# A change to a kernel

A Trainium2 kernel in Tile. Each change is traced through the code before it is run; then its result is given, and at the end why.

## The inputs

From the reference program:

~~~python
kernel_name = 'mk_adj_resnorm_d2_adj_1024_38a92d'
def setup_inputs(seed: int = 0):
    np.random.seed(seed)
    _w = jnp.asarray
    def _rec_inputs():
        import jax
        import jax.numpy as jnp
        _gk = jax.random.key(seed)
        x = -0.0003929 + 0.9999 * jax.random.normal(jax.random.fold_in(_gk, 1), (32, 512, 1024), jnp.float32)
        _w = (1.0 + jnp.arange(512, dtype=jnp.float32)) ** -0.5
        _w = _w / _w.mean()
        _pij = jnp.clip(0.0625 * _w[:, None] * _w[None, :], 0.0, 1.0)
        _a = jax.random.uniform(jax.random.fold_in(_gk, 2), (512, 512)) < _pij
        _a = jnp.logical_or(_a, jnp.swapaxes(_a, -1, -2))
        _a = jnp.logical_or(_a, jnp.eye(512, dtype=bool))
        _af = _a.astype(jnp.float32)
        _af = _af * jax.random.uniform(jax.random.fold_in(_gk, 3), (512, 512), jnp.float32, 0.05, 0.198159)
        adj = _af
        return x, adj
    x, adj = _rec_inputs()
    def _L0_gnn_setup():
        import jax, jax.numpy as jnp
        import numpy as np
        NEG_SLOPE = 0.01
        key = jax.random.key(seed)
        k1, k2, k3, k4, k5 = jax.random.split(key, 5)
        B, C, N, O = (32, 512, 1024, 512)
        x = jax.random.normal(k1, (B, C, N), dtype=jnp.float32)
        wq = jax.random.normal(k2, (C,), dtype=jnp.float32) * (1.0 / np.sqrt(C))
        wk = jax.random.normal(k3, (C,), dtype=jnp.float32) * (1.0 / np.sqrt(C))
        wm = jax.random.normal(k4, (O, C), dtype=jnp.float32) * (1.0 / np.sqrt(C))
        bm = jax.random.normal(k5, (O,), dtype=jnp.float32) * 0.01
        return {'x': x, 'wq': wq, 'wk': wk, 'wm': wm, 'bm': bm}
    _L0_gnn_all = _L0_gnn_setup()
    _L0_gnn_in = {k: v for k, v in _L0_gnn_all.items() if k in ('wq', 'wk', 'bm', )}
    del _L0_gnn_all
    def _L1_gnn_setup():
        import jax, jax.numpy as jnp
        import numpy as np
        DIM = 199
        K_HOP = 3
        def _khop_support(n, k):
            A = np.eye(n, dtype=np.float64)
            idx = np.arange(n)
            A[idx, (idx + 1) % n] = 1.0
            A[(idx + 1) % n, idx] = 1.0
            S = np.linalg.matrix_power(A, k)
            return (S > 0).astype(np.float32)
        key = jax.random.key(seed)
        kx, kk = jax.random.split(key)
        batch, n, f = (256, DIM, 1024)
        x = jax.random.normal(kx, (batch, n, f), dtype=jnp.float32)
        support = jnp.asarray(_khop_support(n, K_HOP))
        limit = float(np.sqrt(6.0 / (n + n)))
        kernel = jax.random.uniform(kk, (n, n), minval=-limit, maxval=limit, dtype=jnp.float32)
        bias = jnp.zeros((f,), dtype=jnp.float32)
        return {'x': x, 'support': support, 'kernel': kernel, 'bias': bias}
    _L1_gnn_all = _L1_gnn_setup()
    _L1_gnn_in = {k: v for k, v in _L1_gnn_all.items() if k in ('bias', )}
    del _L1_gnn_all
    return {
        "x": x,
        "adj": adj,
        "L0_gnn_wq": _L0_gnn_in["wq"],
        "L0_gnn_wk": _L0_gnn_in["wk"],
        "L0_gnn_bm": _L0_gnn_in["bm"],
        "L1_gnn_bias": _L1_gnn_in["bias"],
    }
~~~

## The kernel

This version passes the check below. Parts that the changes do not touch are left out, as marked.

~~~python
from contextlib import ExitStack
import concourse.bass as bass
import concourse.tile as tile
from concourse import mybir
from concourse.masks import make_identity
from concourse._compat import with_exitstack
F32 = mybir.dt.float32
BF16 = mybir.dt.bfloat16
I8 = mybir.dt.int8
U32 = mybir.dt.uint32
AF = mybir.ActivationFunctionType
ALU = mybir.AluOpType
AX = mybir.AxisListType
NEG_SLOPE = 0.01
EPS = 1e-5
# ... lines 16 to 28 left out
):
    nc = tc.nc
    P = 128
    B, C, N = x.shape
    CT = C // P
    NT = N // P
    H = 512
# ... lines 36 to 41 stand in the diff
    NB = N // R + 1
    LAST = N - (NB - 1) * R
# ... lines 44 to 55 stand in the diff
    mhalf = const.tile([P, 1], F32, name="mhalf")
    nc.vector.memset(mhalf, -0.5)
    adj_sb = const.tile([P, CT, C], F32, name="adj_sb")
    nc.sync.dma_start(out=adj_sb, in_=adj.rearrange("(r p) c -> p r c", p=P))
    xall = const.tile([P, 3, CT, N], F32, name="x")
    yall = const.tile([P, CT, N], F32, name="y")
    vall = const.tile([P, CT, N], F32, name="v")
    vec = vall[0 : 3 * CT, CT - 1, 0:P]
    for i, a in enumerate((wq, wk, bm)):
        nc.scalar.dma_start(
# ... lines 66 to 72 stand in the diff
        p0 = half * G
        nc.gpsimd.affine_select(
            out=tri[p0 : p0 + G, 0, :], in_=tri[p0 : p0 + G, 0, :], pattern=[[-2, G]],
            compare_op=ALU.is_ge, fill=0.0, base=half * RH, channel_multiplier=1,
        )
# ... lines 78 to 82 left out
    for row, i in ((0, 0), (G, 1)):
# ... lines 84 to 91 left out
    nc.vector.tensor_scalar(nel, el, -1.0, None, ALU.mult)
    first = const.tile([P, 2 * N - P], BF16, name="first")
    nc.vector.memset(first, TINY)
    nc.gpsimd.affine_select(
        out=first, in_=first, pattern=[[-1, 2 * N - P]], compare_op=ALU.is_ge,
# ... lines 97 to 103 stand in the diff
    for row in (0, G):
        nc.vector.memset(zs[row : row + 1, :, C + 1 : ZW], 0.0)
    xs, vs = {}, {}
    for b in range(B):
        xs[b] = xall[:, b % 3]
        vs[b] = vall if b < B - 2 else xall[:, (b - 1) % 3]
    def load(b, ct):
        nc.sync.dma_start(out=xs[b][:, ct, :], in_=x[b, ct * P : (ct + 1) * P, :])
# ... lines 112 to 160 stand in the diff
        nc.vector.tensor_tensor(a21, a11, a21, ALU.subtract)
    quarters = {
        "A11": a11, "A12": a12, "A22": a22,
        "S1": ws[:, 0], "S2": ws[:, 1], "S3": a21, "S4": ws[:, 2],
    }
    lq = const.tile([P, 2 * NB * G], F32, name="lq")
    lw = lq.rearrange("p (k g) -> p k g", g=G)
    rows = const.tile([P, NT, 3 * ZW], F32, name="rows")
    info = {}
    ranks = {}
    due = {}
    us = {}
    ops = {}
    zps = {}
    tabs = {}
    tds = {}
# ... lines 177 to 218 stand in the diff
        nc.vector.tensor_reduce(qmax, mx[:, 0:P], AX.X, ALU.max)
        nc.vector.tensor_scalar(bw, nel, qmax, None, ALU.mult)
        if to == "v":
            qs = vall[:, b, :]
            nc.scalar.copy(qs, qb)
            qb = qs
# ... lines 225 to 227 left out
        td = tdb[b % 2]
        rank = single.tile([P, NT], F32, name=f"rank_{b}", tag="rank")
        ranki = single.tile([P, NT], U32, name=f"ranki_{b}", tag="ranki")
        sgn = single.tile([P, NT], F32, name=f"sgn_{b}", tag="sgn")
        ranks[b] = (rank, ranki)
        tds[b] = td
# ... lines 234 to 245 stand in the diff
            )
        if turned is None:
            turned = some
        if not turned:
            return
        n0, n1 = turned[0], turned[-1] + 1
        nc.vector.tensor_scalar(ranki[:, n0:n1], rank[:, n0:n1], 3.0, None, ALU.mult)
    def send(b, nt):
        td, ranki = tds[b], ranks[b][1]
        sc = nc.gpsimd.indirect_dma_start(
            out=td[:, :],
            out_offset=bass.IndirectOffsetOnAxis(ap=ranki[:, nt : nt + 1], axis=0),
            in_=zrow[:, nt, :],
            in_offset=None,
            bounds_check=3 * N - 3,
            oob_is_err=False,
        )
        tc.declare_no_dep(sc.ins, group=f"sc_{b}", reason="ranks are distinct")
# ... lines 264 to 270 stand in the diff
    def share(b):
        qs, kc, sgn, qmax = info[b]
        half = single.tile([P, NT], U32, name=f"half_{b}", tag="half")
        nc.vector.tensor_scalar(half, sgn, -0.25, 0.25 * N - 0.25, ALU.mult, ALU.add)
        idx = single.tile([P, NT], U32, name=f"idx_{b}", tag="idx")
        nc.vector.tensor_scalar(idx, half, 2.0, None, ALU.mult)
        t = single.tile([P, 2, NT], F32, name=f"tk_{b}", tag="tk")
        nc.vector.tensor_scalar(t[:, 0, :], kc, qmax, 0.0, ALU.add, ALU.min)
        nc.vector.tensor_scalar(t[:, 1, :], kc, qmax, 0.0, ALU.add, ALU.max)
        tl = single.tile([P, NT], F32, name=f"tl_{b}", tag="tl")
        nc.vector.scalar_tensor_tensor(tl, t[:, 0, :], NEG_SLOPE, t[:, 1, :], ALU.mult, ALU.add)
        ac = single.tile([P, NT, 3], F32, name=f"ac_{b}", tag="ac")
        nc.scalar.activation(ac[:, :, 1], t[:, 0, :], AF.Exp, scale=1.0 - NEG_SLOPE)
        nc.scalar.activation(ac[:, :, 2], t[:, 1, :], AF.Exp, scale=NEG_SLOPE - 1.0)
        info[b] = (idx, ac, kc, tl)
    def fetch(b):
        zd = tds[b].rearrange("(s u) c -> s u c", u=3)
        full = zd[0 : (NB - 1) * R, 0, :].rearrange("(j q p) c -> q p j c", q=2, p=RH)
        for half in range(2):
# ... lines 290 to 301 stand in the diff
        bw = bws[b]
        if part == 0:
            w = single.tile([P, 2, NB], F32, name=f"w_{b}", tag="w")
            tabs[b] = w
        w = tabs[b]
        some = ((NB - 2, NB), (0, 2)) if part == 0 else ((0, NB - 2), (2, NB))
        for i, (j0, j1) in enumerate(some):
            nc.scalar.activation(
                w[:, i, j0:j1], zs[:, j0:j1, 0], AF.Exp,
                bias=bw[:, i : i + 1], scale=el[:, i : i + 1],
            )
        for i, (j0, j1) in enumerate(some):
            if part == 1:
                j0, j1 = max(j0, 1), min(j1, NB - 1)
            k = j0 - 1 if i == 0 else NB - 1 + j0
            by.tensor_tensor(
                lw[:, k : k + j1 - j0],
                tri[:, i, :].unsqueeze(1).to_broadcast([P, j1 - j0, G]),
                w[:, i, j0:j1].unsqueeze(2).to_broadcast([P, j1 - j0, G]),
                ALU.mult,
            )
        if part == 1:
            ends = w.rearrange("p i j -> p (i j)")[:, 0 : 2 * NB : 2 * NB - 1]
# ... lines 325 to 353 stand in the diff
        nc.gpsimd.indirect_dma_start(
            out=rows[:, mt, :],
            out_offset=None,
            in_=tds[b].rearrange("(s u) c -> s (u c)", u=3),
            in_offset=bass.IndirectOffsetOnAxis(ap=idx[:, mt : mt + 1], axis=0),
            bounds_check=N,
            oob_is_err=False,
        )
    def own(b, k0=0, k1=NT):
        idx, ac, kc, tl = info[b]
# ... lines 364 to 374 left out
    def norm(b, k0=0, k1=NT):
        idx, ac, kc, tl = info[b]
# ... lines 377 to 385 left out
    def shares(b, k0=0, k1=NT):
        own(b, k0, k1)
        norm(b, k0, k1)
    def scale(b, some):
        g, ra = mixes[b]
        for k in some:
            u = g[:, k, 1, 1 : C + 1]
            nc.scalar.activation(u, u, AF.Copy, scale=ra[:, k, 1:2])
    def gain(b, some):
        g, ra = mixes[b]
        for i in (2, 0):
            for k in some:
                u = g[:, k, 1, 1 : C + 1]
                nc.vector.scalar_tensor_tensor(
                    u, g[:, k, i, 1 : C + 1], ra[:, k, i : i + 1], u, ALU.mult, ALU.add
                )
        for k in some:
            us.setdefault(b, []).append(g[:, k, 1, 1 : C + 1])
    def stats(key, t):
        who = "_".join(str(i) for i in key)
# ... lines 406 to 417 stand in the diff
    def shift(*key):
        t, mv, rs = due[key]
        nb = small.tile([P, 1], F32, name="nb_" + "_".join(str(i) for i in key), tag="nb")
        nc.vector.scalar_tensor_tensor(nb, mv[:, 0:1], -1.0, rs, ALU.mult, ALU.mult)
        due[key].append(nb)
    def apply(*key, by=None):
        t, mv, rs, nb = due.pop(key)
        if by is None:
# ... lines 426 to 452 stand in the diff
        "T3": y1[:, :, hi], "T4": y1[:, :, lo],
    }
    def part(b, name):
        if name in parts:
# ... lines 457 to 462 left out
    def sums(b, *some):
        for name in some:
            of, less = {
                "T1": ("Y12", "Y11"), "T2": ("Y22", "T1"), "T3": ("Y22", "Y12"), "T4": ("Y21", "T2"),
            }[name]
            nc.vector.tensor_tensor(part(b, name), part(b, of), part(b, less), ALU.subtract)
# ... lines 469 to 477 stand in the diff
                    part(b, y)[:, a, :], start=first and a == 0, stop=a == CT // 2 - 1,
                    skip_group_check=not first,
# ... lines 480 to 494 stand in the diff
        what = {
            "p1": ("A", "u", lo, False), "p5": ("B", "v", hi, False), "u2": ("A", "u", hi, False),
# ... lines 497 to 503 stand in the diff
    def roots(b, *some):
        for mt in some:
            root(1, b, mt)
    def ready(b, *some):
        for mt in some:
            shift(1, b, mt)
        for mt in some:
            apply(1, b, mt)
# ... lines 512 to 525 stand in the diff
            elif i % 2:
                read(names[i // 2])
            if i == 2:
                sums(b, "T3")
# ... lines 530 to 532 left out
    def last(b):
        parted = {}
        def half(mt, h):
            if mt not in parted:
                parted[mt] = small.tile([P, NH, 6], F32, name=f"st_1_{b}_{mt}", tag="st")
# ... lines 538 to 544 stand in the diff
        def done(mt):
            shift(1, b, mt)
            t, mv, rs, nb = due.pop((1, b, mt))
            nc.scalar.activation(t[:, lo], t[:, lo], AF.Identity, bias=nb, scale=rs)
            nc.vector.tensor_scalar(t[:, hi], t[:, hi], rs, nb, ALU.mult, ALU.add)
            for some in (lo, hi):
                nc.sync.dma_start(out=out[b, mt * P : (mt + 1) * P, some], in_=t[:, some])
        def after(i):
# ... lines 553 to 562 left out
            if i in (12, 13):
                whole(i - 10)
            if i == 12:
                ready(b, 0, 1)
        rest(b, after)
# ... lines 568 to 707 stand in the diff
        weigh(1, 1)
        gain(0, (0, 1))
        table(1, 2)
        gain(0, (2, 3))
        table(1, 3)
        peak(2)
        shares(0, NT // 2, NT)
        scale(0, range(NT // 2, NT))
# ... lines 716 to 793 stand in the diff
        s, mid, old = B - 2, B - 1, B - 3
        weigh(mid, 0, by=nc.gpsimd)
        for mt in range(NT // 2, NT):
            pick(s, mt)
        stats1(old, 0, 1)
        table(mid, 0, by=nc.vector)
        roots(old, 0, 1)
        table(mid, 1, by=nc.vector)
        weigh(mid, 1)
        table(mid, 2, by=nc.vector)
        stats1(old, 2)
        ready(old, 0)
        table(mid, 3, by=nc.vector)
# ... lines 807 to 809 left out
        table(mid, 4, by=nc.vector)
# ... lines 811 to 814 left out
        table(mid, 5)
        ready(old, 3)
        share(mid)
        gain(s, (4, 5))
        scale(s, (6, 7))
# ... lines 820 to 836 stand in the diff
            if i in (3, 9):
                k = (i - 3) * 2 // 3
                shares(mid, k, k + NT // 2)
                scale(mid, range(k, k + NT // 2))
            if i in (5, 7):
                gain(mid, (i - 5, i - 4))
            if i == 9:
# ... lines 844 to 855 stand in the diff
        opening()
        for s in range(1, B - 2):
            slot(s)
        end()
# ... lines 860 to 873 left out
    for i, (shape, dtype) in enumerate(_OUTS):
# ... lines 875 to 881 left out
~~~

## The check

Each version is built for the chip and then run in the instruction-level simulator with its race detector on. The run must end, and the outputs must be finite and agree with the reference within bounds. A version can fail by a data race, a semaphore race, a deadlock, NaN or inf, wrong values, a read of memory that it has not written, or a refusal by the build. The simulator fills memory that was never written with NaN and refuses most reads of bytes that still belong to an earlier tile. Tile gives a tile its slot at its first write; tiles of one tag take their slots in the order in which the code first writes them, while other ready work may be reordered; a deadlock over slots is found when the kernel is built.

## Change 1, to the kernel above

~~~diff
--- before.py
+++ after.py
@@ -36,6 +36,8 @@
     NH = N // H
     CE = C // 2 + 1
     ZW = C + 2
+    ZB = ZW + 1
+    SC = 32.0
     G = P // 2
     RH = 60
     R = 2 * RH
@@ -44,12 +46,10 @@
     TL = 48
     NS = 2 * ((NB - 1) * RH + TL)
     const = ctx.enter_context(tc.tile_pool(name="const", bufs=1))
-    tpool = ctx.enter_context(tc.tile_pool(name="tpool", bufs=3))
-    junk = ctx.enter_context(tc.tile_pool(name="junk", bufs=1))
+    tpool = ctx.enter_context(tc.tile_pool(name="tpool", bufs=2))
     small = ctx.enter_context(tc.tile_pool(name="small", bufs=3))
     single = ctx.enter_context(tc.tile_pool(name="single", bufs=1))
-    ps_mm = ctx.enter_context(tc.tile_pool(name="ps_mm", bufs=3, space=bass.MemoryType.PSUM))
-    ps_t = ctx.enter_context(tc.tile_pool(name="ps_t", bufs=1, space=bass.MemoryType.PSUM))
+    ps = ctx.enter_context(tc.tile_pool(name="ps", bufs=1, space=bass.MemoryType.PSUM))
     dram = ctx.enter_context(tc.tile_pool(name="dram", bufs=1, space=bass.MemoryType.DRAM))
     ident = const.tile([P, P], F32, name="ident")
     make_identity(nc, ident)
@@ -66,7 +66,10 @@
             out=vec[i * CT : (i + 1) * CT, :], in_=a.rearrange("(t p) -> t p", p=P)
         )
     nbm = const.tile([P, CT], F32, name="nbm")
-    bias_bc = const.tile([P, N], F32, name="bias_bc")
+    seeds = const.tile([P, 2, H], BF16, name="seeds")
+    nc.vector.memset(seeds, 0.0)
+    ones = const.tile([P, 1], BF16, name="ones")
+    nc.vector.memset(ones, 1.0)
     tri = const.tile([P, 2, G], F32, name="tri")
     nc.vector.memset(tri, 1.0)
     for half in range(2):
@@ -97,7 +100,7 @@
         fill=0.0, base=N - P - 1, channel_multiplier=1,
     )
     zrow = const.tile([P, NT, ZW], F32, name="zrow")
-    zs = const.tile([P, NB, ZW], F32, name="zs")
+    zs = const.tile([P, NB, ZB], F32, name="zs")
     nc.vector.memset(zs, 0.0)
     nc.vector.memset(zs[:, :, 0:1], FAR)
     nc.vector.memset(zs[:, :, C + 1 : ZW], 1.0)
@@ -112,49 +115,68 @@
     for b in range(3):
         for ct in range(CT):
             load(b, ct)
-        if b == 0:
-            nc.sync.dma_start(out=bias_bc, in_=bias.partition_broadcast(P))
+        if b == 1:
+            nc.sync.dma_start(out=yall[:, 0], in_=bias.partition_broadcast(P))
     tdb = [dram.tile([3 * NS, ZW], F32, name=f"td{i}", tag=f"td{i}") for i in range(2)]
     for td in tdb:
         nc.sync.dma_start(
-            out=td.rearrange("(s u) c -> s u c", u=3)[N:NS, 0, :], in_=zs[P + N - NS : P, 0, :]
+            out=td.rearrange("(s u) c -> s u c", u=3)[N:NS, 0, :], in_=zs[P + N - NS : P, 0, 0:ZW]
         )
         odd = td.rearrange("(s w u) c -> s w (u c)", w=2, u=3)
         for r in range(0, NS // 2, P):
             n = min(P, NS // 2 - r)
             nc.sync.dma_start(
-                out=odd[r : r + n, 1, ZW : 3 * ZW],
-                in_=zs[0:n, 0:2, :].rearrange("p j c -> p (j c)"),
-            )
-    wmT = const.tile([P, CT, ZW], F32, name="wmT")
+                out=odd[r : r + n, 0, ZW : 3 * ZW].rearrange("p (j c) -> p j c", j=2)[:, :, 0:1],
+                in_=zs[0:n, 0:2, 1:2],
+            )
+            nc.sync.dma_start(
+                out=odd[r : r + n, 1, ZW : 3 * ZW].rearrange("p (j c) -> p j c", j=2),
+                in_=zs[0:n, 0:2, 0:ZW],
+            )
+    wb = const.tile([P, 7, CT // 2, CE], F32, name="wb")
     w1 = adj_sb
+    left, right = slice(0, CE), slice(CE, ZW)
+    def bank(tag, shape, name):
+        return ps.tile(shape, F32, name=name, tag=tag)
     def turn_weights():
-        pt = ps_t.tile([P, N], F32, name="pt_v", tag="t")
+        pt = bank("T", [P, N], "pt_v")
         nc.tensor.transpose(pt[:, 0 : 3 * CT], vec, ident[0 : 3 * CT, 0 : 3 * CT])
-        nc.vector.tensor_copy(wmT[:, :, 0], pt[:, 0:CT])
-        nc.vector.tensor_copy(wmT[:, :, C + 1], pt[:, CT : 2 * CT])
+        for i in range(2):
+            nc.vector.tensor_copy(wb[:, 2 * i + 1, :, 0], pt[:, 2 * i : 2 * i + 2])
+            nc.vector.tensor_copy(wb[:, 2 * i, :, CE - 1], pt[:, CT + 2 * i : CT + 2 * i + 2])
         nc.vector.tensor_scalar(nbm, pt[:, 2 * CT : 3 * CT], -1.0, None, ALU.mult)
-        for ct in range(CT):
-            pt = ps_mm.tile([P, C], F32, name=f"pt_{ct}", tag="mm")
+        for ct in (2, 3, 0, 1):
+            pt = bank("ABCT"[ct], [P, C], f"pt_{ct}")
             for ot in range(CT):
                 nc.tensor.transpose(
                     pt[:, ot * P : (ot + 1) * P], adj_sb[:, ot, ct * P : (ct + 1) * P], ident
                 )
-            if ct % 2:
-                nc.scalar.copy(wmT[:, ct, 1 : C + 1], pt)
-            else:
-                nc.vector.tensor_copy(wmT[:, ct, 1 : C + 1], pt)
+            i = 2 * (ct // 2)
+            nc.vector.tensor_copy(wb[:, i, ct % 2, 0 : CE - 1], pt[:, C // 2 : C])
+            nc.scalar.copy(wb[:, i + 1, ct % 2, 1:CE], pt[:, 0 : C // 2])
+        for to, of, less in ((4, 1, 0), (5, 3, 4), (6, 2, 5), (1, 3, 1)):
+            nc.vector.tensor_tensor(wb[:, to], wb[:, of], wb[:, less], ALU.subtract)
+    def seed_bias():
+        part = yall[:, 1, 0:H].bitcast(BF16)
+        b0 = yall[:, 0]
+        nc.vector.tensor_tensor(b0[:, H:N], b0[:, H:N], b0[:, 0:H], ALU.subtract)
+        for i, row in enumerate((0, 32, 64)):
+            nc.vector.tensor_copy(part, b0)
+            nc.vector.tensor_copy(
+                seeds[row : row + 1].rearrange("p h c -> p (h c)"), part[row : row + 1]
+            )
+            if i < 2:
+                nc.vector.tensor_tensor(b0, b0, part, ALU.subtract)
     lo, hi = slice(0, H), slice(H, N)
     C2 = C // 2
     ws = const.tile([P, 3, CT // 2, C2], F32, name="ws")
     a11, a12 = w1[:, 0 : CT // 2, 0:C2], w1[:, CT // 2 : CT, 0:C2]
     a21, a22 = w1[:, 0 : CT // 2, C2:C], w1[:, CT // 2 : CT, C2:C]
     def square_weights():
-        nc.vector.tensor_tensor(w1, adj_sb, adj_sb, ALU.mult)
+        nc.vector.scalar_tensor_tensor(w1, adj_sb, SC, adj_sb, ALU.mult, ALU.mult)
         for ct in range(CT):
-            nc.vector.tensor_tensor(
-                w1[:, ct, ct * P : (ct + 1) * P], w1[:, ct, ct * P : (ct + 1) * P], ident, ALU.add
-            )
+            w = w1[:, ct, ct * P : (ct + 1) * P]
+            nc.vector.scalar_tensor_tensor(w, ident, SC, w, ALU.mult, ALU.add)
         nc.vector.tensor_tensor(ws[:, 0], a21, a22, ALU.add)
         nc.vector.tensor_tensor(ws[:, 1], ws[:, 0], a11, ALU.subtract)
         nc.vector.tensor_tensor(ws[:, 2], a12, ws[:, 1], ALU.subtract)
@@ -177,42 +199,82 @@
     mixes = {}
     bws = {}
     qbs = {}
+    junks = {}
     tops = {}
-    def keep(b, nt):
-        nc.scalar.copy(
-            zrow[:, nt, :].rearrange("p (h c) -> p h c", h=2), zps.pop((b, nt))[:, :, 0:CE]
-        )
-    def project(b, nt, part, kept=True):
+    halves = {
+        "P1": ("A11", 0, "A"), "P2": ("A12", 2, "C"), "P3": ("S4", 3, "B"), "P4": ("A22", 6, "A"),
+        "P5": ("S1", 4, "B"), "P6": ("S2", 5, "A"), "P7": ("S3", 1, "A"),
+    }
+    order = [
+        (g, f"P{p}", i)
+        for g, p in (
+            (0, 2), (0, 1), (0, 5), (0, 6), (0, 3), (0, 7), (1, 2), (0, 4),
+            (1, 5), (1, 1), (1, 3), (1, 6), (1, 7), (1, 4),
+        )
+        for i in range(2)
+    ]
+    NP = len(order)
+    Q = 2 * P
+    def side(b, g, name):
         xb = xs[b]
-        if part == 0:
-            zps[b, nt] = ps_mm.tile([P, 2, H], F32, name=f"zp_{b}_{nt}", tag="mm")
-        zp = zps[b, nt]
-        for ct in range(part * CT // 2, (part + 1) * CT // 2):
-            for h in range(2):
+        if name[0] == "A":
+            c, n = (int(i) - 1 for i in name[1:])
+            n, c = c, n
+            return xb[:, 2 * c : 2 * c + 2, n * H + g * Q : n * H + (g + 1) * Q]
+        i = int(name[1]) - 1
+        if g == 1 and b > 2:
+            return rows[:, i, :].rearrange("p (u c) -> p u c", u=3)[:, 0:3:2, 0:Q]
+        of = vall if g == 1 else yall
+        return of[:, 2:4, i * Q : (i + 1) * Q]
+    def mix(b, g, *some, by=nc.vector):
+        for i in some:
+            of, op, more = {
+                1: ("A21", ALU.add, "A22"), 2: ("S1", ALU.subtract, "A11"),
+                3: ("A11", ALU.subtract, "A21"), 4: ("A12", ALU.subtract, "S2"),
+            }[i]
+            by.tensor_tensor(side(b, g, f"S{i}"), side(b, g, of), side(b, g, more), op)
+    def project(b, i, j=None):
+        for g, name, m in order[i : i + 1 if j is None else j]:
+            a, w, at = halves[name]
+            first = name in ("P1", "P2", "P5")
+            if first and m == 0:
+                zps[g, at] = bank(at, [P, 2, H], f"zp_{at}_{b}_{g}")
+            for c in range(2):
                 nc.tensor.matmul(
-                    zp[:, h, 0:CE],
-                    xb[:, ct, nt * P : (nt + 1) * P],
-                    wmT[:, ct, h * CE : (h + 1) * CE],
-                    start=(ct == 0),
-                    stop=(ct == CT - 1),
+                    zps[g, at][:, m, 0:CE],
+                    side(b, g, a)[:, c, m * P : (m + 1) * P],
+                    wb[:, w, c, :],
+                    start=first and c == 0,
+                    stop=c == 1,
+                    skip_group_check=not first,
                 )
-        if part == 1 and kept:
-            keep(b, nt)
+    def keep(b, g, *some):
+        for what in some:
+            at, half, n, seen = {
+                "p1": ("A", right, 0, False), "p5": ("B", left, 4, False),
+                "u2": ("A", left, 0, False), "11": ("C", right, 0, True),
+                "12": ("B", left, 0, True), "22": ("A", left, 4, True), "21": ("A", right, 4, False),
+            }[what]
+            to = zrow[:, n + 2 * g : n + 2 * g + 2, half]
+            of = zps[g, at][:, :, 0:CE]
+            if seen:
+                nc.vector.tensor_tensor(to, of, to, ALU.add)
+            else:
+                nc.scalar.copy(to, of)
     def peak(b):
         tops[b] = small.tile([P, 1], F32, name=f"q8_{b}", tag="q8")
         nc.vector.tensor_reduce(tops[b], zrow[:, :, 0], AX.X, ALU.max)
-        kc = small.tile([P, NT], F32, name=f"kc_{b}", tag="kc")
-        nc.vector.tensor_copy(kc, zrow[:, :, C + 1])
+        info[b] = small.tile([P, NT], F32, name=f"kc_{b}", tag="kc")
+    def ends(b):
+        nc.vector.tensor_copy(info[b][1], zrow[:, :, C + 1])
         nc.vector.memset(zrow[:, :, C + 1], 1.0)
-        info[b] = kc
     def spread(b, to="lq"):
-        pool, tag = (ps_mm, "mm") if to == "v" else (ps_t, "t")
-        qb = pool.tile([P, N], F32, name=f"qb_{b}", tag=tag)
+        qb = bank("B" if to == "v" else "T", [P, N], f"qb_{b}")
         for nt in range(NT):
             nc.tensor.transpose(
                 qb[:, nt * P : (nt + 1) * P], zrow[:, nt, 0:1].to_broadcast([P, P]), ident
             )
-        mx = ps_mm.tile([P, N], F32, name=f"mx_{b}", tag="mm")
+        mx = bank("C", [P, N], f"mx_{b}")
         nc.tensor.transpose(mx[:, 0:P], tops.pop(b).to_broadcast([P, P]), ident)
         qmax = small.tile([P, 1], F32, name=f"qmax_{b}", tag="qmax")
         bw = small.tile([P, 2], F32, name=f"bw_{b}", tag="bw")
@@ -234,12 +296,14 @@
         bws[b] = bw
         info[b] = (qs, info[b], sgn, qmax)
         qbs[b] = qb
+        junk = yall[:, 1] if b < 2 else tpool.tile([P, ZW], F32, name=f"junk_{b}", tag="ts")
+        junks[b] = junk.bitcast(I8)
     def place(b, *some, turned=None):
         rank, ranki = ranks[b]
         qs = qbs[b]
         for nt in some:
             o = N - P - nt * P
-            lt = junk.tile([P, N], I8, name=f"lt_{b}_{nt}", tag="lt")
+            lt = junks[b][:, 0:N]
             nc.vector.scalar_tensor_tensor(
                 lt, qs, zrow[:, nt, 0:1], first[:, o : o + N],
                 ALU.subtract, ALU.is_lt, accum_out=rank[:, nt : nt + 1],
@@ -264,7 +328,7 @@
         tc.add_to_no_dep_group(f"sc_{b}", sc.ins)
     def count(b, nt):
         qs, kc, sgn, qmax = info[b]
-        sg = junk.tile([P, N], I8, name=f"sg_{b}_{nt}", tag="sg")
+        sg = junks[b][:, N : 2 * N]
         nc.scalar.activation(
             sg, qs, AF.Sign, bias=kc[:, nt : nt + 1], accum_out=sgn[:, nt : nt + 1]
         )
@@ -290,12 +354,12 @@
             r = (NB - 1) * R + half * RH
             n = min(RH, N - r)
             nc.sync.dma_start(
-                out=zs[half * G + 1 : half * G + 1 + n, NB - 1, :], in_=zd[r : r + n, 0, :]
+                out=zs[half * G + 1 : half * G + 1 + n, NB - 1, 0:ZW], in_=zd[r : r + n, 0, :]
             )
         for j0, j1 in ((0, 2), (NB - 2, NB - 1), (2, NB - 2)):
             for half in range(2):
                 nc.sync.dma_start(
-                    out=zs[half * G + 1 : half * G + 1 + RH, j0:j1, :],
+                    out=zs[half * G + 1 : half * G + 1 + RH, j0:j1, 0:ZW],
                     in_=full[half, :, j0:j1, :],
                 )
     def weigh(b, part, by=nc.vector):
@@ -325,29 +389,35 @@
             nc.vector.tensor_tensor(
                 lw[:, 2 * NB - 2 :], tri, ends.unsqueeze(2).to_broadcast([P, 2, G]), ALU.mult
             )
-    def table(b, step, by=nc.gpsimd, pool=ps_t):
+    def table(b, step, by=nc.gpsimd, on=None, at="T"):
         td = tds[b].rearrange("(s w u) c -> s w u c", w=2, u=3)
-        tp = pool.tile([P, 2, H], F32, name=f"tp_{b}_{step}", tag="t" if pool is ps_t else "mm")
+        tp = bank(at, [P, 2, H], f"tp_{b}_{step}")
         js = (NB - 1 - step, step)
         ks = (js[0] - 1 if js[0] else 2 * NB - 2, 2 * NB - 1 if js[1] == NB - 1 else NB - 1 + js[1])
         for h in range(2):
             for i, j in enumerate(js):
                 nc.tensor.matmul(
                     tp[i * G : (i + 1) * G, h, 0:CE], lw[:, ks[i], :],
-                    zs[:, j, h * CE : (h + 1) * CE], start=True, stop=True,
+                    zs[:, j, 1 + h * CE : 1 + (h + 1) * CE], start=True, stop=True,
                 )
-        ts = tpool.tile([P, ZW], F32, name=f"ts_{b}_{step}", tag="ts")
+        if step < NB // 2:
+            ts = tpool.tile([P, ZW], F32, name=f"ts_{b}_{step}", tag="ts")
+        else:
+            ts = zs[:, NB - 1 - step if step < NB - 1 else NB // 2 + 1, 1:ZB]
         nc.scalar.copy(ts.rearrange("p (h c) -> p h c", h=2), tp[:, :, 0:CE])
         for i, j in enumerate(js):
             to = j - 1 + 2 * i
             if 0 <= to < NB and i == 0:
-                by.tensor_copy(zs[0:1, to, 1:ZW], ts[0:1, 1:ZW])
+                by.tensor_copy(zs[0:1, to, 1:ZW], ts[0:1, 0 : ZW - 1])
+            elif 0 <= to < NB and on is not None:
+                on.tensor_copy(zs[G : G + 1, to, 1:ZW], ts[G : G + 1, 0 : ZW - 1])
             elif 0 <= to < NB:
-                nc.scalar.copy(zs[G : G + 1, to, 1:ZW], ts[G : G + 1, 1:ZW])
+                nc.scalar.copy(zs[G : G + 1, to, 1:ZW], ts[G : G + 1, 0 : ZW - 1])
         for i, j in enumerate(js):
             n = RH if j < NB - 1 else TL
             nc.sync.dma_start(
-                out=td[j * RH : j * RH + n, 0, 1 + i, :], in_=ts[i * G + 1 : i * G + 1 + n, :]
+                out=td[j * RH : j * RH + n, 0, 1 + i, 1:ZW],
+                in_=ts[i * G + 1 : i * G + 1 + n, 0 : ZW - 1],
             )
     def pick(b, mt):
         idx = info[b][0]
@@ -406,12 +476,12 @@
         st = small.tile([P, NH, 6], F32, name=f"st_{who}", tag="st")
         for h in range(NH):
             nc.vector.bn_stats(st[:, h, :], t[:, h * H : (h + 1) * H])
-        mv = small.tile([P, 2], F32, name=f"mv_{who}", tag="mv")
+        mv = small.tile([P, 2], F32, name=f"mv_{who}", tag="mv", bufs=4)
         nc.vector.bn_aggr(mv, st)
         due[key] = [t, mv]
     def root(*key):
         mv = due[key][1]
-        rs = small.tile([P, 1], F32, name="rs_" + "_".join(str(i) for i in key), tag="rs")
+        rs = small.tile([P, 1], F32, name="rs_" + "_".join(str(i) for i in key), tag="rs", bufs=4)
         nc.gpsimd.tensor_scalar(rs, mv[:, 1:2], EPS, None, ALU.add)
         nc.gpsimd.tensor_tensor(rs, rs, mhalf, ALU.pow)
         due[key].append(rs)
@@ -426,27 +496,36 @@
             nc.scalar.activation(t, t, AF.Identity, bias=nb, scale=rs)
         else:
             by.tensor_scalar(t, t, rs, nb, ALU.mult, ALU.add)
-    def turn(b, ot, pool=ps_mm):
+    def turn(b, ot, at="C"):
         ub = us[b]
-        op = pool.tile([P, N], F32, name=f"op_{b}_{ot}", tag="mm" if pool is ps_mm else "t")
+        op = bank(at, [P, N], f"op_{b}_{ot}")
         for mt in range(NT):
             nc.tensor.transpose(
                 op[:, mt * P : (mt + 1) * P], ub[mt][:, ot * P : (ot + 1) * P], ident
             )
         tops[b, ot] = op
     def add(b, ot):
+        sm = small.tile([P, 1], F32, name=f"sm_{b}_{ot}", tag="sm", bufs=2)
         nc.vector.scalar_tensor_tensor(
-            yall[:, ot], tops.pop((b, ot)), nbm[:, ot : ot + 1], xs[b][:, ot], ALU.max, ALU.add
-        )
+            yall[:, ot], tops.pop((b, ot)), nbm[:, ot : ot + 1], xs[b][:, ot], ALU.max, ALU.add,
+            accum_out=sm,
+        )
+        due[0, b, ot] = sm
     def settle(b, ot):
-        if ot > 0:
-            shift(0, b, ot - 1)
-        stats((0, b, ot), yall[:, ot])
-        if ot > 0:
-            apply(0, b, ot - 1)
-    def join(b, ot):
-        add(b, ot)
-        settle(b, ot)
+        sm = due[0, b, ot]
+        nm, sq, r = (
+            small.tile([P, 1], F32, name=f"{i}_{b}_{ot}", tag=i) for i in ("nm", "sq", "r")
+        )
+        nc.scalar.activation(nm, sm, AF.Copy, scale=-1.0 / N)
+        nc.scalar.activation(xs[b][:, ot], yall[:, ot], AF.Square, bias=nm, accum_out=sq)
+        nc.gpsimd.tensor_scalar(r, sq, N * EPS, None, ALU.add)
+        nc.gpsimd.tensor_tensor(r, r, mhalf, ALU.pow)
+        due[0, b, ot] = nm, r
+    def finish(b, ot):
+        nm, r = due.pop((0, b, ot))
+        nb = small.tile([P, 1], F32, name=f"nb_{b}_{ot}", tag="nb0", bufs=2)
+        nc.scalar.activation(nb, nm, AF.Copy, scale=r)
+        nc.scalar.activation(yall[:, ot], yall[:, ot], AF.Identity, bias=nb, scale=r)
     y1, y2 = yall[:, 0 : CT // 2], yall[:, CT // 2 : CT]
     parts = {
         "Y11": y1[:, :, lo], "Y12": y1[:, :, hi], "Y21": y2[:, :, lo], "Y22": y2[:, :, hi],
@@ -469,9 +548,14 @@
     def layer1(b):
         v = vs[b]
         row = {"u": slice(0, CT // 2), "v": slice(CT // 2, CT)}
-        def make(w, y, at, first, m, some=range(CT // 2)):
-            if 0 in some and first and m == 0:
-                ops[b, at] = ps_mm.tile([P, 2, H], F32, name=f"o{at}_{b}", tag="mm")
+        def seed(at):
+            o = ops[b, at] = bank(at, [P, 2, H], f"o{at}_{b}")
+            for m in range(2):
+                nc.tensor.matmul(o[:, m, :], ones.to_broadcast([P, P]), seeds[:, "AB".index(at), :], start=True, stop=True)
+        def make(w, y, at, m, some=range(CT // 2)):
+            first = at == "C"
+            if first and m == 0:
+                ops[b, at] = bank(at, [P, 2, H], f"o{at}_{b}")
             for a in some:
                 nc.tensor.matmul(
                     ops[b, at][:, m, :], quarters[w][:, a, m * P : (m + 1) * P],
@@ -480,15 +564,16 @@
                 )
         def read(at, of, half, seen, m=None):
             to, o = v[:, row[of], half], ops[b, at]
-            more = to if seen else bias_bc[:, half].unsqueeze(1).to_broadcast([P, 2, H])
             if m is not None:
-                to, o, more = to[:, m, :], o[:, m, :], more[:, m, :]
-            nc.vector.tensor_tensor(to, o, more, ALU.add)
+                to, o = to[:, m, :], o[:, m, :]
+            if seen:
+                nc.vector.tensor_tensor(to, o, to, ALU.add)
+            else:
+                nc.scalar.copy(to, o)
         mul = []
         for of in (
-            ("A11", "Y11", "A", True), ("S1", "T1", "B", True), ("S2", "T2", "A", False),
-            ("S4", "Y22", "B", False), ("S3", "T3", "A", False), ("A12", "Y21", "C", True),
-            ("A22", "T4", "A", False),
+            ("A11", "Y11", "A"), ("S1", "T1", "B"), ("S2", "T2", "A"), ("A12", "Y21", "C"),
+            ("S3", "T3", "A"), ("S4", "Y22", "B"), ("A22", "T4", "A"),
         ):
             for m in range(2):
                 mul.append(lambda *some, of=(*of, m): make(*of, *some))
@@ -497,7 +582,7 @@
             "12": ("B", "u", hi, True), "22": ("A", "v", hi, True), "11": ("C", "u", lo, True),
             "21": ("A", "v", lo, False),
         }
-        return mul, lambda name, m=None: read(*what[name], m)
+        return seed, mul, lambda name, m=None: read(*what[name], m)
     def stats1(b, *some):
         for mt in some:
             stats((1, b, mt), vs[b][:, mt])
@@ -512,14 +597,16 @@
             store(b, mt)
     def store(b, mt):
         nc.sync.dma_start(out=out[b, mt * P : (mt + 1) * P, :], in_=vs[b][:, mt])
-    names = ("p1", "p5", "u2", "12", "22", "11", "21")
+    names = ("p1", "p5", "u2", "11", "22", "12", "21")
     def rest(b, after):
-        mul, read = layer1(b)
+        seed, mul, read = layer1(b)
+        seed("A")
         for i in range(len(mul)):
+            if i == 2:
+                seed("B")
             mul[i]()
             if i == 0:
-                shift(0, b, CT - 1)
-                apply(0, b, CT - 1)
+                finish(b, CT - 1)
                 sums(b, "T2")
             if b == B - 1 and i > 5:
                 read(names[i // 2], i % 2)
@@ -538,7 +625,7 @@
             nc.vector.bn_stats(parted[mt][:, h, :], vs[b][:, mt, h * H : (h + 1) * H])
         def whole(mt):
             half(mt, 0)
-            mv = small.tile([P, 2], F32, name=f"mv_1_{b}_{mt}", tag="mv")
+            mv = small.tile([P, 2], F32, name=f"mv_1_{b}_{mt}", tag="mv", bufs=4)
             nc.vector.bn_aggr(mv, parted[mt])
             due[1, b, mt] = [vs[b][:, mt], mv]
             root(1, b, mt)
@@ -568,140 +655,150 @@
         done(2)
         done(3)
     def phase(s, mid, new, old):
-        mul, read = layer1(s)
+        seed, mul, read = layer1(s)
+        more = new + 1 < B
         def rank(*some):
             for nt in some:
                 place(new, nt, turned=(nt - 1, nt) if nt % 2 else ())
+                if nt == 0:
+                    ends(new)
                 count(new, nt)
-        mul[0]((0,))
-        table(mid, NB - 1, pool=ps_mm)
-        shift(0, s, CT - 1)
-        apply(0, s, CT - 1)
-        for mt in (2, 3):
-            if old is not None:
-                apply(1, old, mt)
-                store(old, mt)
-        mul[0]((1,))
+        finish(s, CT - 1)
+        seed("A")
+        table(mid, NB - 1, at="C")
+        mul[0]()
         mul[1]()
         pick(mid, 0)
         pick(mid, 1)
         rank(0)
+        read("p1")
+        seed("B")
         mul[2]()
         mul[3]()
-        sums(s, "T2")
-        read("p1")
         rank(1)
         send(new, 0)
         send(new, 1)
         pick(mid, 2)
         pick(mid, 3)
+        sums(s, "T2")
+        rank(2)
+        read("p5")
         mul[4]()
         mul[5]()
-        rank(2)
-        read("p5")
         rank(3)
         send(new, 2)
         send(new, 3)
         if new < B - 1:
             pick(mid, 4)
+        sums(s, "T4")
+        read("u2")
         mul[6]()
         mul[7]()
+        rank(4)
         sums(s, "T3")
-        rank(4)
-        read("u2")
-        mul[8]()
-        mul[9]()
         rank(5)
         send(new, 4)
         send(new, 5)
         if new < B - 1:
             pick(mid, 5)
+        read("11")
+        mul[8]()
+        mul[9]()
         rank(6)
         rank(7)
         send(new, 6)
         send(new, 7)
-        sums(s, "T4")
         if new < B - 1:
             pick(mid, 6)
             pick(mid, 7)
         fetch(new)
+        if more:
+            mix(new + 1, 0, 1, 2)
+        read("22")
         mul[10]()
         mul[11]()
-        read("22")
+        shares(mid, 0, NT // 2)
+        scale(mid, range(NT // 2))
+        read("12")
         mul[12]()
         mul[13]()
-        read("12")
-        read("11")
-        shares(mid, 0, NT // 2)
-        scale(mid, range(NT // 2))
+        if more:
+            mix(new + 1, 0, 4, 3)
+        gain(mid, (0, 1))
         read("21")
-        gain(mid, (0, 1))
         gain(mid, (2, 3))
+    kept = {
+        3: (0, "p1", "11"), 5: (0, "p5"), 7: (0, "u2"), 9: (0, "12"), 11: (0, "22"), 15: (0, "21"),
+        17: (1, "p5"), 19: (1, "p1", "11"), 21: (1, "12"), 23: (1, "u2"), 25: (1, "22"), 27: (1, "21"),
+    }
+    kept[21], kept[23] = (), (1, "u2", "12")
+    def whole(b, before={}, after={}):
+        mix(b, 0, 1, 2, 4, 3)
+        mix(b, 1, 1, 2, 4, 3)
+        for i in range(NP):
+            for f in before.get(i, ()):
+                f()
+            project(b, i)
+            if kept.get(i):
+                keep(b, *kept[i])
+            for f in after.get(i, ()):
+                f()
     def begin():
         turn_weights()
-        for z in range(NT):
-            project(0, z, 0)
-            project(0, z, 1)
+        whole(0)
         square_weights()
         peak(0)
         spread(0, "v")
+        ends(0)
         for some in ((0,), (1, 2), (3, 4), (5, 6), (7,)):
             place(0, *some)
             for nt in some:
                 send(0, nt)
         fetch(0)
-        for z in range(NT):
-            if z == NT - 2:
-                weigh(0, 0)
-            if z == NT - 1:
-                table(0, 0)
-            project(1, z, 0)
-            if z == NT - 1:
-                table(0, 1)
-                weigh(0, 1)
-            project(1, z, 1)
-            if z < NT - 2:
-                count(0, z)
+        seed_bias()
+        whole(
+            1,
+            before={
+                21: (lambda: weigh(0, 0),),
+                24: (lambda: table(0, 0),),
+                26: (lambda: table(0, 1), lambda: weigh(0, 1)),
+            },
+            after={
+                i: (lambda z=z: count(0, z),) for z, i in enumerate((3, 7, 10, 14, 17, 21))
+            },
+        )
         peak(1)
         spread(1, "v")
-        for z in range(NT):
-            step = 2 * z + 2
-            if 2 * z < NT:
-                place(1, 2 * z, 2 * z + 1)
-            if step < NB:
-                table(0, step)
-            if z == NT - 1:
-                table(1, 0)
-            if z > 0:
-                keep(2, z - 1)
-            if z == 0:
-                count(0, NT - 2)
-            if z == 1:
-                share(0)
-            project(2, z, 0)
-            if z < NT // 2:
-                send(1, 2 * z)
-            if step + 1 < NB:
-                table(0, step + 1)
-            if z == NT - 1:
-                table(1, 1)
-            if z == 0:
-                count(0, NT - 1)
-            project(2, z, 1, kept=False)
-            if z < NT // 2:
-                send(1, 2 * z + 1)
-            if z == NT // 2 - 1:
-                for mt in range(NT // 2):
-                    pick(0, mt)
-                fetch(1)
-                for mt in range(NT // 2, NT):
-                    pick(0, mt)
-            if z == NT - 2:
-                weigh(1, 0)
-            if z >= NT // 2 - 1:
-                for nt in range(2 * z - 6, min(2 * z - 4, NT)):
-                    count(1, nt)
-        keep(2, NT - 1)
+        ends(1)
+        def pair(nt):
+            place(1, nt, nt + 1)
+            send(1, nt)
+            send(1, nt + 1)
+        def gather():
+            for mt in range(NT // 2):
+                pick(0, mt)
+            fetch(1)
+            for mt in range(NT // 2, NT):
+                pick(0, mt)
+        whole(
+            2,
+            before={
+                0: (lambda: pair(0), lambda: table(0, 2), lambda: count(0, 6)),
+                2: (lambda: pair(4), lambda: table(0, 3), lambda: count(0, 7)),
+                4: (lambda: pair(2), lambda: table(0, 4), lambda: share(0)),
+                5: (lambda: pair(6), lambda: table(0, 5)),
+                7: (lambda: table(0, 6),),
+                9: (lambda: table(0, 7),),
+                11: (lambda: table(0, 8),),
+                12: (gather,),
+                13: (lambda: count(1, 0), lambda: count(1, 1)),
+                16: (lambda: count(1, 2), lambda: count(1, 3)),
+                19: (lambda: count(1, 4), lambda: count(1, 5)),
+                23: (lambda: count(1, 6), lambda: count(1, 7), lambda: weigh(1, 0)),
+                25: (lambda: table(1, 0),),
+                27: (lambda: table(1, 1),),
+            },
+        )
     def opening():
         shares(0, 0, NT // 2)
         scale(0, range(NT // 2))
@@ -716,78 +813,91 @@
         gain(0, range(NT // 2, NT))
         share(1)
         for ot in range(CT):
-            turn(0, ot)
+            turn(0, ot, "CA"[ot % 2])
+            table(1, 4 + ot)
+            add(0, ot)
+            settle(0, ot)
+            if ot > 0:
+                finish(0, ot - 1)
             if ot == CT - 1:
                 sums(0, "T1")
-            table(1, 4 + ot, pool=ps_t if ot < CT - 1 else ps_mm)
-            join(0, ot)
-            root(0, 0, ot)
             load(3, ot)
         spread(2)
         phase(0, 1, 2, None)
     def slot(s):
         new, mid, old = s + 2, s + 1, s - 1
-        tz = NT // 2
-        for z in range(NT):
-            step, ot = 2 * (z - tz), z - tz
-            if z == NT - 1:
-                turn(s, CT - 1)
-                sums(s, "T1")
-            project(new, z, 0)
-            if step >= 0:
-                table(mid, step)
-            if ot == 0:
-                roots(old, 0, 1)
-            if ot == 1:
-                root(0, s, 0)
-            if ot == 2:
-                roots(old, 2, 3)
-            if z == NT - 1:
-                add(s, CT - 1)
-            if 0 < ot < CT - 1:
-                turn(s, ot)
-            if z == NT - 1:
-                shift(0, s, CT - 2)
-                apply(0, s, CT - 2)
-            project(new, z, 1)
-            if z == 0:
-                shares(s, NT // 2, NT)
-                scale(s, (4, 5))
-                stats1(old, 0)
-                gain(s, (4, 5))
-            if z == 1:
-                weigh(mid, 0)
-                scale(s, (6, 7))
-                gain(s, (6, 7))
-            if z == 3:
-                stats1(old, 1)
-            if step == 0:
-                weigh(mid, 1)
-            if step >= 0:
-                table(mid, step + 1, pool=ps_mm if z == NT - 1 else ps_t)
-            if ot == 0:
-                turn(s, ot)
-            if step == 4:
-                share(mid)
-            if 0 <= ot < CT - 1:
-                join(s, ot)
-                if ot > 0:
-                    root(0, s, ot)
-            if ot == 0:
-                for mt in (0, 1):
-                    shift(1, old, mt)
-                    apply(1, old, mt, by=nc.vector)
-                    store(old, mt)
-            if ot == 1:
-                stats1(old, 2, 3)
-            if ot == 2:
-                for mt in (2, 3):
-                    shift(1, old, mt)
-            if new + 1 < B and z >= tz:
+        def step(i, j=None):
+            for i in range(i, i + 1 if j is None else j):
+                project(new, i)
+                if kept.get(i):
+                    keep(new, *kept[i])
+        step(0, 2)
+        stats1(old, 0)
+        step(2, 4)
+        shares(s, NT // 2, NT)
+        scale(s, (4, 5))
+        step(4, 6)
+        stats1(old, 1)
+        roots(old, 0, 1)
+        scale(s, (6, 7))
+        mix(new, 1, 1, 2)
+        step(6, 8)
+        gain(s, (4, 5))
+        step(8, 10)
+        mix(new, 1, 4, 3)
+        gain(s, (6, 7))
+        step(10, 12)
+        stats1(old, 2)
+        weigh(mid, 0)
+        step(12, 16)
+        stats1(old, 3)
+        roots(old, 2, 3)
+        weigh(mid, 1)
+        step(16, 18)
+        table(mid, 0)
+        step(18, 20)
+        for mt in (0, 1):
+            shift(1, old, mt)
+            apply(1, old, mt, by=nc.vector)
+            store(old, mt)
+        table(mid, 1)
+        step(20, 22)
+        table(mid, 2)
+        share(mid)
+        step(22, 24)
+        table(mid, 3)
+        for mt in (2, 3):
+            shift(1, old, mt)
+            apply(1, old, mt, by=nc.vector)
+            store(old, mt)
+        turn(s, 0)
+        add(s, 0)
+        settle(s, 0)
+        step(24)
+        table(mid, 4)
+        turn(s, 1)
+        add(s, 1)
+        settle(s, 1)
+        finish(s, 0)
+        step(25)
+        table(mid, 5)
+        turn(s, 2)
+        add(s, 2)
+        settle(s, 2)
+        finish(s, 1)
+        step(26)
+        table(mid, 6)
+        peak(new)
+        step(27)
+        turn(s, 3)
+        add(s, 3)
+        settle(s, 3)
+        finish(s, 2)
+        sums(s, "T1")
+        table(mid, 7)
+        if new + 1 < B:
+            for ot in range(CT):
                 load(new + 1, ot)
-        peak(new)
-        stats((0, s, CT - 1), yall[:, CT - 1])
-        root(0, s, CT - 1)
         spread(new)
         phase(s, mid, new, old)
     def end():
@@ -820,17 +930,19 @@
         table(mid, 6)
         gain(s, (6, 7))
         table(mid, 7)
-        turn(s, 0)
-        turn(s, 1)
+        turn(s, 0, "A")
+        turn(s, 1, "B")
         table(mid, NB - 1)
-        turn(s, 2)
-        turn(s, 3)
+        turn(s, 2, "C")
+        turn(s, 3, "A")
         some = {1: (0, 1), 2: (2, 3, 4), 3: (5, 6, 7)}
         for ot in range(CT):
+            add(s, ot)
+            settle(s, ot)
+            if ot > 0:
+                finish(s, ot - 1)
             if ot == CT - 1:
                 sums(s, "T1")
-            join(s, ot)
-            root(0, s, ot)
             for mt in some.get(ot, ()):
                 pick(mid, mt)
         def after(i):
@@ -844,12 +956,14 @@
                 gain(mid, range(NT // 2, NT))
         rest(s, after)
         for ot in range(CT):
-            turn(mid, ot, pool=ps_mm if ot else ps_t)
+            turn(mid, ot, "TCBA"[ot])
         for ot in range(CT):
+            add(mid, ot)
+            settle(mid, ot)
+            if ot > 0:
+                finish(mid, ot - 1)
             if ot == CT - 1:
                 sums(mid, "T1")
-            join(mid, ot)
-            root(0, mid, ot)
         last(mid)
     with tc.manual_schedule():
         begin()
~~~

### Trace

1. Hunks in order.
 - Sizes: ZB=515, SC=32. `tpool` goes from 3 to 2 bufs. `junk`, `ps_mm` and `ps_t` go; one `ps` pool has tags A, B, C, T.
 - `bias_bc` goes; `seeds`, `ones` come; `zs` is one column wider; the bias lands in `yall[:, 0]`.
 - The `td` initialisation also writes column 0 of u=1,2 at w=0.
 - `wmT` becomes `wb` [P,7,2,257]; `seed_bias` is new; `square_weights` scales by 32.
 - `project`/`keep` become a seven-product scheme (`halves`, `order`, `side`, `mix`, `kept`).
 - `ends` leaves `peak`; the junk is `yall[:, 1]` or a "ts" tile.
 - `table` drops column 0 and puts `ts` into `zs` from step 4.
 - The layer-0 norm becomes `sm`, `nm`, `sq`, `r`; `mv` and `rs` get 4 bufs.
 - `layer1` has seeds and a new product order; `phase`, `begin`, `slot`, `opening`, `end` are reordered.

2. Is the projection algebra right? `wb` 0..3 hold the right-top, left-top, right-bottom and left-bottom quarters. The updates are 4=1-0, 5=3-4, 6=2-5, and last 1=3-1. With the column halves exchanged these are T1, T2, T4, T3, matching P5, P6, P4, P7. For `side`, "A12" gives n=0, c=1, the top tokens and second channels. S1..S4 are formed in the order 1, 2, 4, 3, so S4 finds S2. The result is the Winograd form.

3. Do the keeps meet finished sums? `order` indices: 0-1 P2, 2-3 P1, 4-5 P5, 6-7 P6, 8-9 P3, 10-11 P7, 12-13 P2 of g=1, 14-15 P4. `kept[3]` copies A (P1), then adds C (P2). At 7, A=P1+P6; at 9, B=P5+P3 is added; at 11, A is U3; at 15, P4 is in. For g=1, P3 ends at 21 and "12" is read at 23, after "u2" in the same tuple. `zps[1, "A"]` starts at 18, after the read at 15; B at 16 after 9; C at 12 after 3. Each `m` is its own 2 KiB bank, so `start` clears no neighbour.

4. PSUM space: four tags of [P,1024] fp32, two banks each, make exactly eight.
 Deadlock in `end`? `turn(s, 0, "A")` and `turn(s, 3, "A")` share one slot, and `add(s, 0)` is written after both. TensorE waits there, but VectorE's `add(s, 0)` needs only `op_s_0`, already produced, so the release comes. In `slot`, each turn in C follows `add` of its predecessor, and the first follows the C read at 19. In `phase`, `table(mid, NB - 1, at="C")` follows the `qmax` read of `mx`, and T holds `qb` through `rank(7)` with no table in T meanwhile.

5. Seeds: `ones.to_broadcast([P, P])` against `seeds`, nonzero only in rows 0, 32, 64, gives the three-part bias. A gets b_lo, B gets b_hi-b_lo. The seed's `start=True` clears and sets the bits; `make` then uses `start=False` and adds, as the Trainium skill states for a set has_written bit. "12" = B + u2 gives b_hi; "22" = A + p5 gives b_hi; "11" and "21" carry b_lo. All four are right.

6. Scale: `r` = (sum of squares + N·EPS)^-0.5, which is the true factor over sqrt(1024)=32. The weights carry 32 on both `adj*adj` and the identity, so the product is unchanged. `nb = nm * r` matches `nm` = -mean.

7. Does the new read order overwrite T1 or T2? Their places are in left-out lines. In `phase`, `read("p1")` now precedes the S1·T1 products. The old `rest` already read "p1" at i=1, before `mul[2]`, so in `rest` T1 is not in u-lo; for `phase`, whose batches have `vs[b]` = `vall`, this rests on the left-out lines. T4 now precedes "u2", which only shortens T2's life. T2 is formed before "p5" writes v-hi. T3 and T4 overwrite Y12 and Y11 after T1 and P1 have used them.

8. `mix(new + 1, 0, 1, 2)` writes `yall[:, 2:4, 0:512]`, which is Y21. Its last users are `mul[6]`, `mul[7]` and `sums(s, "T4")`, all earlier. S4 and S3 take Y22 after `mul[11]`. They live until index 15 of the next slot; `add(s, 2)` writes there after index 25. For g=1, the S tiles sit in `rows` slots 0..3, u=0 and 2; `gain(mid, (0..3))` in the preceding phase was the last reader, and `pick` refills only in the next phase. The `us` slices are u=1, disjoint.

9. Does `ts` inside `zs` destroy live data? NB=9. Steps 4..8 use slots 4, 3, 2, 1, 5. Step 5 has js=(3,5), and slot 3 served i=1 at step 3. Step 8 has js=(0,8), and slot 5 was finished at step 5. Carries go to j-1 and j+1, never into the slot just used. Column 0 (FAR) is spared because `ts` starts at 1. `fetch` restores rows 1..60 and 65..124 with columns 0..513; column 514 receives sums of zeros. Rows 61..63 keep finite residue, but earlier they held a one in the ones column, so a nonzero weight would already have spoiled the sums. Rows 0 and 64 are rewritten by carries before use.

10. Unwritten reads? `pick` gathers whole 1542-element rows. Column 0 of u=1,2 at w=0 now comes only from the new DMA with zeros from `zs[0:n, 0:2, 1:2]`; it covers all 528 rows. `table` writes columns 1..513 from `ts` 0..512. Columns and rows are complete.

11. `ends(new)` fills `kc` after `place(new, 0)` and before `count(new, 0)` and `send(new, 0)`. `peak(new)` before index 27 reads column 0, and the left halves end at 25. Junk needs 2048 bytes; the tile has 2056. `lt` and `sg` are disjoint ranges.

12. SBUF, per partition. Large tiles sum to 512+8192+49152+16384+16384+512+3840+16448+18540+14392+6144+4608+49344+2048+4112 = 210612 of about 212,800. Visible small tiles at 32-byte padding take about 2030, leaving under 200 for the left-out tiles of `own` and `norm`. Net growth is about 544 bytes. This is close, and the total cannot be formed from printed lines.

13. `last` has a second open point: `names` swaps "11" and "12", and the statistics in lines 553 to 562 are left out. No printed line reads u-hi statistics before i=10 or 11.

14. Weighing: no printed line yields a fault. The riskiest new access is `ts` inside `zs`, closed by `fetch` rewriting `0:ZW` and by the carries. What remains is the SBUF margin and the hidden statistics in `last`. The forecast is a pass.

Verdict before the run: it passes the check (chance of passing: 75 in 100).

### Result

The version passed the check.

## Why change 1 passed

A near version deadlocked:

~~~text
DeadlockException: Deadlock detected!
Tile oB_0_1042 (needed by I-1043, InstMatmult from kernel.py::550) is waiting for a slot of tag 'B' of pool 'ps' (bufs=1); all of that tag's slots are held by qb_2_993.
If the tiles on a line above must be live at the same time, raise bufs= for their tag or give some of them another tag.
  line 987, in kernel: with _tile.TileContext(nc) as tc:
~~~

From that version to this one (the hunks that bear on the fault; 5 others are left out):

~~~diff
--- before.py
+++ after.py
@@ -266,5 +270,5 @@
         nc.vector.memset(zrow[:, :, C + 1], 1.0)
     def spread(b, to="lq"):
-        qb = bank("B", [P, N], f"qb_{b}")
+        qb = bank("B" if to == "v" else "T", [P, N], f"qb_{b}")
         for nt in range(NT):
             nc.tensor.transpose(
@@ -386,7 +390,7 @@
                 lw[:, 2 * NB - 2 :], tri, ends.unsqueeze(2).to_broadcast([P, 2, G]), ALU.mult
             )
-    def table(b, step, by=nc.gpsimd, on=None):
+    def table(b, step, by=nc.gpsimd, on=None, at="T"):
         td = tds[b].rearrange("(s w u) c -> s w u c", w=2, u=3)
-        tp = bank("T", [P, 2, H], f"tp_{b}_{step}")
+        tp = bank(at, [P, 2, H], f"tp_{b}_{step}")
         js = (NB - 1 - step, step)
         ks = (js[0] - 1 if js[0] else 2 * NB - 2, 2 * NB - 1 if js[1] == NB - 1 else NB - 1 + js[1])
@@ -662,5 +666,5 @@
         finish(s, CT - 1)
         seed("A")
-        table(mid, NB - 1)
+        table(mid, NB - 1, at="C")
         mul[0]()
         mul[1]()
~~~

The tightest place is the single slot of each PSUM tag while `phase` runs. `qb` of batch `new` is read by `place` in every `rank(0)` to `rank(7)`, so its slot frees only after `rank(7)`. Meanwhile layer 1 opens A, B and C. In this version `bank("B" if to == "v" else "T", ...)` puts the long-lived `qb` in T. The one table step inside `phase` is sent elsewhere by `table(mid, NB - 1, at="C")`, where `mx` is already finished with, so nothing else asks for T until `rank(7)` is done. The `"v"` form may use B because `qb` is copied to `vall` and `place` then reads the copy.

The near version put every `qb` in B. Its message says `oB_0_1042` waits for tag 'B', held by `qb_2_993`: `seed("B")` of batch 0 against `spread(2)`. The rest of the cycle is read from the code, and is likely this. TensorE stops at `seed("B")`, so `mul[6]` and `mul[7]` behind it never run. VectorE's `read("11")` needs them and is written before `rank(6)` and `rank(7)`, which must finish before B is free. The deciding rule, one slot held until its last reader, comes from the message and the code. The earlier kernel had its long-lived `qb` in `ps_t` and that table in `ps_mm`.

On a chip. No chip run of this version is shown, and a pass in the simulator leaves that open.

The trace in hindsight. The forecast was right. Step 4 decided it: T holds `qb` through `rank(7)` with no table there, and C is free of `mx`. It did not ask what would hold B at `seed("B")`, which is the point the near version failed on. Two statements are false. The first is in step 8, "They live until index 15 of the next slot". S4 is last used by P3 at index 9 and S3 by P7 at index 11; indices 14 and 15 are P4, which takes A22. The second is in step 9, "Rows 0 and 64 are rewritten by carries before use": at step 1 the matmul for i=1 reads every row of slot 1, while the carry into its row 0 comes only at step 6, so it reads what `ts` left there at step 7 of the batch before. That is harmless only if the weight of that row in that direction is zero, which rests on left-out lines; the earlier kernel read an old carry there in the same way. The recounted 210612 bytes and 544 bytes of growth hold. The pass settles the open space total of step 12 and, in the simulator, the left-out statistics of step 13; both rested on unseen lines, as did the places of T1 and T2 in step 7.

To carry over. When PSUM pools are merged into one-slot tags under `tc.manual_schedule()`, list for each tile its last reader in written order, and check that no other tile of its tag is first written before it by an engine whose later work that reader's queue waits on ahead of that reader.
